# A change to a kernel

A Trainium2 kernel in Tile for eight cores. Each change is traced through the code before it is run; then its result is given, and at the end why.

## The inputs

From the reference program:

~~~python
kernel_name = 'mk_sandwich_d1_jaxref_r4_20619d'
~~~

The reference program's inputs, by name, type and shape, before any split over the cores:

~~~text
L0_attn_hidden_states: bfloat16 [2, 2048, 256]
L0_attn_wq: bfloat16 [256, 1024]
L0_attn_wk: bfloat16 [256, 1024]
L0_attn_wv: bfloat16 [256, 1024]
L0_attn_wo: bfloat16 [1024, 256]
L0_attn_rel_bias: bfloat16 [32, 16]
L0_ffn_gate_w: bfloat16 [8, 256]
L0_ffn_gate_b: bfloat16 [8]
L0_ffn_expert_w: bfloat16 [8, 256, 256]
L0_ffn_expert_b: bfloat16 [8, 256]
~~~

## The kernel

This version passes the check below. Parts that the changes do not touch are left out, as marked.

~~~python
import math
import numpy as np
from concourse import bass, mybir
from concourse.kernels.custom_comms.mesh import (
    tile_mesh_allgather_device,
    tile_mesh_alltoall_device,
)
from concourse.masks import make_identity
F32 = mybir.dt.float32
F16 = mybir.dt.float16
BF16 = mybir.dt.bfloat16
I32 = mybir.dt.int32
# ... lines 13 to 15 left out
GROUPS = [list(range(8))]
EPS = 1e-5
# ... lines 18 to 36 left out
def kernel(tc, ins, outs):
# ... lines 38 to 49 left out
    from contextlib import ExitStack
    with ExitStack() as st:
        const = st.enter_context(tc.tile_pool(name="const", bufs=1))
        work = st.enter_context(tc.tile_pool(name="work", bufs=2))
        ptp = st.enter_context(tc.tile_pool(name="ptp", bufs=16))
        PS = bass.MemoryType.PSUM
        ps_acc = st.enter_context(tc.tile_pool(name="ps_acc", bufs=1, space=PS))
        ps_m = st.enter_context(tc.tile_pool(name="ps_m", bufs=2, space=PS))
        scores_pool = ExitStack()
        ps_s = scores_pool.enter_context(tc.tile_pool(name="ps_s", bufs=2, space=PS))
        ET = mybir.EngineType
        st.enter_context(
            tc.manual_schedule(engines={ET.PE, ET.Activation, ET.DVE, ET.SP, ET.Pool})
        )
        x_own = const.tile([128, 4, 256], BF16, name="x_own")
        def load_own(s):
            nc.sync.dma_start(
                out=x_own[:, s, :], in_=x_flat[bass.ds(pid * 128 + s * 1024, 128), :]
            )
        w_s = {}
        def load_w(n, w):
            t = const.tile([128, 2, 128], BF16, name="w_" + n)
            nc.sync.dma_start(
                out=t[:],
                in_=w[:, bass.ds(pid * 128, 128)].rearrange("(k p) f -> p k f", p=128),
# ... lines 75 to 77 left out
        load_own(1)
        rb = const.tile([32, 2], BF16, name="rb")
        nc.sync.dma_start(out=rb[:], in_=relb[:, bass.ds(pid * 2, 2)])
        load_w("k", wk)
        load_w("q", wq)
        load_w("v", wv)
        load_own(2)
        load_own(3)
        oh = const.tile([32, 513], BF16, name="oh")
        nc.scalar.dma_start(out=oh[:], in_=onehot[:, :])
        wz = const.tile([128, 512], BF16, name="wz")
        nc.vector.memset(wz[:], 0.0)
        eps_t = const.tile([128, 1], F32, name="eps_t")
        nc.vector.memset(eps_t[:], EPS)
        ident = const.tile([128, 128], F16, name="ident")
        make_identity(nc, ident[:])
        jflip = const.tile([128, 128], BF16, name="jflip")
        nc.gpsimd.memset(jflip[:], 0.0)
        nc.gpsimd.affine_select(
            out=jflip[:], in_=jflip[:], compare_op=ALU.not_equal, fill=1.0,
            base=-127, pattern=[[1, 128]], channel_multiplier=1,
        )
        identb = const.tile([128, 128], BF16, name="identb")
        nc.vector.tensor_copy(identb[:], ident[:])
        ones_f = const.tile([128, 1], F32, name="ones_f")
        nc.vector.memset(ones_f[:], 1.0)
        ones_h = const.tile([128, 1], F16, name="ones_h")
        nc.vector.memset(ones_h[:], 1.0)
        eb_s = const.tile([128, 8 * 256], BF16, name="eb_s")
        row0 = const.tile([128, 128], BF16, name="row0")
        wo_s = const.tile([128, 8, 256], BF16, name="wo_s")
        ew_s = const.tile([128, 8, 2, 256], BF16, name="ew_s")
        gw_s = const.tile([8, 256], BF16, name="gw_s")
        gb_s = const.tile([128, 8], BF16, name="gb_s")
        def late_loads():
            nc.sync.dma_start(out=wo_s[:], in_=wo.rearrange("(r p) d -> p r d", p=128))
            nc.sync.dma_start(
                out=ew_s[:], in_=ew.rearrange("e (h p) d -> p e h d", p=128)
            )
            nc.sync.dma_start(out=gw_s[:], in_=gate_w[:, :])
            nc.sync.dma_start(out=gb_s[:], in_=gate_b[None, :].to_broadcast([128, 8]))
            nc.gpsimd.memset(eb_s[:], 0.0)
            nc.sync.dma_start(
                out=eb_s[0:1, :], in_=eb.rearrange("e o -> (e o)")[None, :]
            )
            nc.gpsimd.memset(row0[:], 0.0)
            nc.gpsimd.memset(row0[0:1, :], 1.0)
        def rsqrt_act(dst, var):
            sd = work.tile([128, 1], F32, name="rs_sd")
            nc.scalar.activation(sd[:], var, ACT.Sqrt, bias=eps_t[:])
            nc.vector.reciprocal(dst, sd[:])
        def rsqrt_seed(dst, var, eps=EPS):
            v = work.tile([128, 1], F32, name="rs_v")
            h = work.tile([128, 1], F32, name="rs_h")
            nc.vector.tensor_scalar(v[:], var, eps, None, ALU.add)
            nc.vector.tensor_scalar(
                dst.bitcast(I32), v[:].bitcast(I32), -0.5, float(0x5F3759DF), ALU.mult, ALU.add
            )
            nc.vector.tensor_scalar(h[:], v[:], -0.5, None, ALU.mult)
            return h
        def rsqrt_newton(dst, h):
            t = work.tile([128, 1], F32, name="rs_t")
            for _ in range(3):
                nc.vector.scalar_tensor_tensor(
                    t[:], dst, h[:, 0:1], dst, ALU.mult, ALU.mult
                )
                nc.vector.scalar_tensor_tensor(dst, t[:], 1.5, dst, ALU.add, ALU.mult)
                yield
        def ln_stats(src, tag):
            stt = work.tile([128, 6], F32, name="l_st" + tag)
            mv = work.tile([128, 2], F32, name="l_mv" + tag)
            rs = work.tile([128, 1], F32, name="l_rs" + tag)
            nc.vector.bn_stats(stt[:], src)
            nc.vector.bn_aggr(mv[:], stt[:])
            return mv, rs
        def ln_apply(dst, src, mv, rs):
            nc.vector.tensor_scalar(
                dst, src, mv[:, 0:1], rs[:], ALU.subtract, ALU.mult
            )
        c_far = const.tile([128, 2], F32, name="c_far")
# ... lines 158 to 164 stand in the diff
            nc.sync.dma_start(out=scratch[:, :], in_=eb2[:])
            for h in range(2):
# ... lines 167 to 173 stand in the diff
                    oh[:, 512:513], start=True, stop=True,
                )
# ... lines 176 to 182 stand in the diff
        xall = [const.tile([128, 8, 256], F16, name=f"xall{s}") for s in range(4)]
        stats = {}
        def tok_stats(s):
            stats[s] = ln_stats(x_own[:, s, :], f"x{s}")
        def tok_rs(s):
            mv, rs = stats[s]
            rsqrt_act(rs[:], mv[:, 1:2])
        xns = {}
        def tok_norm(s):
            mv, rs = stats[s]
            xns[s] = work.tile([128, 256], F16, name="p_xn")
            ln_apply(xns[s][:], x_own[:, s, :], mv, rs)
        def tok_send(s):
            pt = ps_m.tile([128, 2, 128], F16, name="misc")
            for k in range(2):
                nc.tensor.transpose(
                    pt[:, k, :], xns[s][:, k * 128 : (k + 1) * 128], ident[:]
                )
            nc.vector.tensor_copy(xs[s][:], pt[:])
            tile_mesh_allgather_device(
                tc, xall[s][:], xs[s][:].rearrange("p k t -> p (k t)"),
                "R P F -> S P R F", replica_groups=GROUPS,
            )
        def tok_background(s):
            tok_stats(s)
            yield
            mv, rs = stats[s]
            h = rsqrt_seed(rs[:], mv[:, 1:2])
            yield
            yield from rsqrt_newton(rs[:], h)
# ... lines 213 to 218 stand in the diff
                dst = ps_s.tile([128, 2, 512], F32, name="S")[:, 0, :]
            for _ in range(n):
                nc.tensor.matmul(dst, wz[:, 0:128], wz[:], start=True, stop=True)
        KT, QT, VL, VR = {}, {}, {}, {}
        for b in range(2):
            KT[b] = const.tile([128, 2048], F16, name=f"kt_{b}")
            QT[b] = const.tile([128, 2048], F16, name=f"qt_{b}")
            VL[b] = const.tile([128, 16, 2, 65], BF16, name=f"vl_{b}")
            VR[b] = const.tile([128, 16, 2, 65], BF16, name=f"vr_{b}")
            nc.gpsimd.memset(VL[b][:, :, :, 64:65], 1.0)
        def xslice(s, j):
# ... lines 230 to 235 stand in the diff
            pp = ps_m.tile([128, 256], F32, name="misc")
            for k in range(2):
                nc.tensor.matmul(
                    pp[:], w_s[n][:, k, :], xslice(s, j)[:, :, k, :],
                    start=k == 0, stop=k == 1,
                )
# ... lines 242 to 248 stand in the diff
            for t in range(2):
                for k in range(2):
                    nc.tensor.matmul(
# ... lines 252 to 266 stand in the diff
        def scores(b, qc, kp):
            s = ps_s.tile([128, 2, 512], F32, name="S")
            for j in range(2):
                kt = kp * 2 + j
                for h in range(2):
                    r = slice(h * 64, h * 64 + 64)
                    nc.tensor.matmul(
                        s[:, h, j * 256 : (j + 1) * 256],
                        KT[b][r, kt * 128 : (kt + 1) * 128],
                        QT[b][r, qc * 256 : (qc + 1) * 256],
                        start=True, stop=True,
                    )
            return s
        def expo(s):
            p = ptp.tile([128, 2, 512], BF16, name="P")
            nc.scalar.activation(p[:], s[:], ACT.Exp)
            return p
        def band(qc, kp, p):
            for j in range(2):
                kt = kp * 2 + j
                blocks = [q for q in (2 * qc, 2 * qc + 1) if abs(q - kt) <= 1]
                if blocks:
                    lo = j * 256 + (blocks[0] - 2 * qc) * 128
                    w = 128 * len(blocks)
                    c0 = (blocks[0] - kt) * 128 + 128
                    nc.vector.tensor_tensor(
                        p[:, :, lo : lo + w], p[:, :, lo : lo + w], et[:, :, c0 : c0 + w],
                        ALU.mult,
                    )
        def av(b, qc, kp, p, accs, first, last):
            for j in range(2):
                kt = kp * 2 + j
                for h in range(2):
                    for qb in range(2):
                        V = VR if kt - (2 * qc + qb) >= 2 else VL
                        c = (h * 2 + qb) * 65
                        for half in range(2):
                            r = slice(half * 64, half * 64 + 64)
                            nc.tensor.matmul(
                                accs[half][:, c : c + 65],
                                p[r, h, j * 256 + qb * 128 : j * 256 + (qb + 1) * 128],
                                V[b][r, kt, h, :],
                                start=first and j == 0 and h == 0 and qb == 0,
                                stop=last and j == 1,
                                skip_group_check=True,
                            )
        def finish(b, qc, accs):
            tmp = work.tile([128, 260], F32, name="f_tmp")
            nc.vector.tensor_copy(tmp[:], accs[0][:, 0:260])
            sm = work.tile([128, 2, 2, 65], F32, name="f_sum")
            nc.vector.tensor_tensor(
                sm[:].rearrange("p h q d -> p (h q d)"), tmp[:], accs[1][:, 0:260], ALU.add
            )
            yield
            i = (b * 8 + qc) * 4
            r = rall[:, i : i + 4]
            nc.vector.reciprocal(r, sm[:, :, :, 64].rearrange("p h q -> p (h q)"))
            o = work.tile([128, 2, 2, 64], BF16, name="f_o")
            nc.vector.tensor_tensor(
                o[:].rearrange("p q h d -> p h q d"),
                sm[:, :, :, 0:64],
                r.rearrange("p (h q) -> p h q", h=2)[:, :, :, None].to_broadcast([128, 2, 2, 64]),
                ALU.mult,
# ... lines 330 to 335 stand in the diff
                nc.tensor.transpose(
                    pt[:, qb * 128 : (qb + 1) * 128],
# ... lines 338 to 343 stand in the diff
            )
            if qc % 4 == 3:
                tile_mesh_alltoall_device(
                    tc, recvs[s][:], sends[s][:], replica_groups=GROUPS
                )
        x1 = const.tile([128, 4, 256], F32, name="x1")
        x2T = const.tile([128, 4, 2, 128], F16, name="x2T")
# ... lines 351 to 378 stand in the diff
            yield from rsq(mv, rs)
            xn = work.tile([128, 256], F16, name="po_xn")
# ... lines 381 to 409 stand in the diff
        def expert_prep(e):
            pt = ps_m.tile([128, 2, 256], BF16, name="misc")
            for k in range(2):
                for h in range(2):
                    nc.tensor.transpose(
                        pt[:, k, h * 128 : (h + 1) * 128],
# ... lines 416 to 459 stand in the diff
            nc.vector.tensor_tensor(d[:], top[:, 0:1], top[:, 1:2], ALU.subtract)
            dgap[b] = d
        nratio, epsg = {}, {}
        def gate_values(b):
# ... lines 464 to 469 stand in the diff
            nc.vector.reciprocal(rg[:], g[:])
            nratio[b] = const.tile([128, 1], F32, name=f"g_ratio{b}")
            epsg[b] = const.tile([128, 1], F32, name=f"g_eps{b}")
            nc.vector.scalar_tensor_tensor(
                nratio[b][:], th[:], -1.0, rg[:], ALU.add, ALU.mult
            )
            nc.vector.scalar_tensor_tensor(
                epsg[b][:], rg[:], 4 * EPS, rg[:], ALU.mult, ALU.mult
            )
# ... lines 479 to 489 stand in the diff
                    dst, x2T[:, s, k, :], ewT[:, k, sl], start=k == 0, stop=False
                )
# ... lines 492 to 504 stand in the diff
            nc.scalar.activation(dummy[:], ones_f[:], func)
        ge0 = const.tile([128, 2, 2, 256], F32, name="ge0")
        ge2 = const.tile([128, 8, 256], F32, name="ge2")
        ge3 = const.tile([128, 2, 256], F32, name="ge3")
        y = const.tile([128, 4, 256], F32, name="y")
        ymv = const.tile([128, 4, 2], F32, name="ymv")
        yrs = const.tile([128, 4], F32, name="yrs")
        def mix(s, ga, gb):
            nc.vector.scalar_tensor_tensor(
                y[:, s, :], gb, nratio[s // 2][:, 0:1], ga, ALU.mult, ALU.subtract
            )
        def mix_stats(s):
            stt = work.tile([128, 6], F32, name="y_st")
            nc.vector.bn_stats(stt[:], y[:, s, :])
            nc.vector.bn_aggr(ymv[:, s, :], stt[:])
        def out_row(s, eng):
            b = s // 2
            if eng is nc.gpsimd:
                nb = work.tile([128, 1], F32, name="y_nb")
                eng.tensor_tensor(nb[:], ymv[:, s, 0:1], yrs[:, s : s + 1], ALU.mult)
                eng.tensor_scalar(nb[:], nb[:], -1.0, 0.0, ALU.mult, ALU.add)
                eng.tensor_scalar(
                    y[:, s, :], y[:, s, :], yrs[:, s : s + 1], nb[:], ALU.mult, ALU.add
                )
            else:
                eng.tensor_scalar(
                    y[:, s, :], y[:, s, :], ymv[:, s, 0:1], yrs[:, s : s + 1],
                    ALU.subtract, ALU.mult,
                )
            eng.tensor_tensor(fin[b][:, s % 2, :], x1[:, s, :], y[:, s, :], ALU.subtract)
        def store(s, src):
            nc.sync.dma_start(
                out=out_flat[s * 1024 : (s + 1) * 1024, :].rearrange(
                    "(r p) d -> p r d", p=128
                ),
                in_=src,
            )
        warm(8)
        tok_stats(0)
        tok_rs(0)
        tok_norm(0)
        tok_stats(1)
        tok_send(0)
        warm(3)
        tok_rs(1)
        tok_norm(1)
        tok_send(1)
# ... lines 552 to 585 stand in the diff
        order += [(1, 7, k) for k in range(7, -1, -1)]
# ... lines 587 to 609 stand in the diff
                    yield from hidden0()
        def do_av():
            nonlocal na, accs
            b, qc, kp = av_order[na]
            if na % 8 == 0:
# ... lines 615 to 630 stand in the diff
            if i >= hold:
                for _ in range(2):
                    if na < N and where[av_order[na]] <= i - (2 if i >= 24 else 5):
                        g = do_av()
                        if g:
                            new.append(g)
                            hold = i + 2
# ... lines 638 to 719 stand in the diff
        ysd = work.tile([128, 2], F32, name="y_sd")
        nc.scalar.activation(ysd[:], ymv[:, 2:4, 1], ACT.Sqrt, bias=epsg[1][:])
        nc.vector.reciprocal(yrs[:, 2:4], ysd[:])
        out_row(2, nc.vector)
        out_row(3, nc.vector)
        outs_t = [fall[1][:], fall[2][:]]
        with tc.collective(replica_groups=GROUPS, shared_outs=outs_t, sems=2) as cc:
            incs = [
                cc.remote_dma_broadcast_einops(
                    outs_t[i], fin[1][:, i, :], remote_sem=cc.sems[i],
                    repeat="R P F -> S P R F",
                )
                for i in range(2)
            ]
            for i in range(2):
                cc.wait_inc(cc.sems[i], incs[i], acquire=[outs_t[i]])
        for i in range(2):
            store(2 + i, fall[1 + i][:])
~~~

## The check

Each version is built for the chip and then run in the instruction-level simulator with its race detector on. The run must end, and the outputs must be finite and agree with the reference within bounds. A version can fail by a data race, a semaphore race, a deadlock, NaN or inf, wrong values, a read of memory that it has not written, or a refusal by the build. The simulator fills memory that was never written with NaN and refuses most reads of bytes that still belong to an earlier tile. Tile gives a tile its slot at its first write; tiles of one tag take their slots in the order in which the code first writes them, while other ready work may be reordered; a deadlock over slots is found when the kernel is built. The race detector takes semaphore waits and drains, with what follows from them, as order. Queue order serves between TensorE's matmuls and transposes, except in the row-tile case below; on another engine it does not order a compute instruction's write after an earlier compute instruction's read, whatever the distance. It also counts as data races, when nothing orders them, two engines on one PSUM bank and 32-partition quadrant, reads included; two matmuls from different row tiles of one tiling mode into one bank and quadrant; and two Pool instructions in which different Q7 cores both read or both write the same 16 partitions, the cores being counted from each operand's start partition. A wait on an engine's compute instruction covers its earlier compute instructions. Most reads of SBUF or PSUM bytes last written under another tensor's name are refused, padding included.

## Change 1, to the kernel above

~~~diff
--- before.py
+++ after.py
@@ -158,7 +158,7 @@
         et = const.tile([128, 2, 384], BF16, name="et")
         hk = const.tile([128, 2, 384], BF16, name="hk")
         def bias_table_a():
-            pb = ps_m.tile([128, 512], F32, name="misc")
+            pb = ps_acc.tile([128, 512], F32, name="acc0")
             nc.tensor.matmul(pb[0:2, :], rb[:], oh[:, 0:512], start=True, stop=True)
             eb2 = const.tile([2, 512], BF16, name="eb2")
             nc.scalar.activation(eb2[:], pb[0:2, :], ACT.Exp)
@@ -167,7 +167,7 @@
                 base = scratch[h, 0:384]
                 ap = bass.AP(tensor=base.tensor, offset=base.offset, ap=[[1, 128], [1, 384]])
                 nc.sync.dma_start(out=hk[:, h, :], in_=ap)
-            pc = ps_m.tile([128, 512], F32, name="misc")
+            pc = ps_m.tile([128, 256], F32, name="misc")
             for h in range(2):
                 nc.tensor.matmul(
                     pc[:, h : h + 1], rb[:, h : h + 1].to_broadcast([32, 128]),
@@ -176,7 +176,7 @@
             nc.scalar.activation(c_far[:], pc[:, 0:2], ACT.Exp)
         def bias_table_b():
             for h in range(2):
-                pf = ps_m.tile([128, 512], F32, name="misc")
+                pf = ps_acc.tile([128, 512], F32, name=f"acc{h}")
                 nc.tensor.matmul(pf[:, 0:384], jflip[:], hk[:, h, :], start=True, stop=True)
                 nc.vector.tensor_copy(et[:, h, :], pf[:, 0:384])
         xs = [const.tile([128, 2, 128], F16, name=f"xs{s}") for s in range(4)]
@@ -213,6 +213,7 @@
             tok_norm(s)
             yield
             yield
+            yield from take()
             tok_send(s)
         def warm(n, dst=None):
             if dst is None:
@@ -230,6 +231,12 @@
             return xall[s][:, 2 * j : 2 * j + 2, :].rearrange(
                 "p r (k t) -> p r k t", k=2
             )
+        later = []
+        room = [True]
+        def take():
+            while not room[0]:
+                yield
+            room[0] = False
         def proj(n, s, j, eng=None):
             b, o = s // 2, (s % 2) * 1024 + j * 256
             dst = (KT if n == "k" else QT)[b][:, o : o + 256]
@@ -242,7 +249,7 @@
             if eng is nc.scalar:
                 nc.scalar.copy(dst, pp[:])
             else:
-                nc.vector.tensor_copy(dst, pp[:])
+                later.append(lambda: nc.vector.tensor_copy(dst, pp[:]))
         def proj_v(s, j):
             b, t0 = s // 2, (s % 2) * 8 + j * 2
             pv = ps_m.tile([128, 2, 128], F32, name="misc")
@@ -252,15 +259,20 @@
                         pv[:, t, :], xslice(s, j)[:, t, k, :], w_s["v"][:, k, :],
                         start=k == 0, stop=k == 1,
                     )
-            nc.vector.tensor_copy(
-                VL[b][:, t0 : t0 + 2, :, 0:64],
-                pv[:].rearrange("p t (h d) -> p t h d", h=2),
-            )
-            for h in range(2):
-                nc.gpsimd.tensor_scalar(
-                    VR[b][:, t0 : t0 + 2, h, :], VL[b][:, t0 : t0 + 2, h, :],
-                    c_far[:, h : h + 1], 0.0, ALU.mult, ALU.add,
-                )
+            def evac():
+                nc.vector.tensor_copy(
+                    VL[b][:, t0 : t0 + 2, :, 0:64],
+                    pv[:].rearrange("p t (h d) -> p t h d", h=2),
+                )
+                for h in range(2):
+                    nc.gpsimd.tensor_scalar(
+                        VR[b][:, t0 : t0 + 2, h, :], VL[b][:, t0 : t0 + 2, h, :],
+                        c_far[:, h : h + 1], 0.0, ALU.mult, ALU.add,
+                    )
+            later.append(evac)
+        def flush():
+            while later:
+                later.pop(0)()
         rall = const.tile([128, 64], F32, name="rall")
         sends = [const.tile([128, 8, 128], BF16, name=f"send{s}") for s in range(4)]
         recvs = [const.tile([128, 8, 128], BF16, name=f"recv{s}") for s in range(4)]
@@ -330,6 +342,7 @@
             )
             yield
             yield
+            yield from take()
             s = b * 2 + qc // 4
             pt = ps_m.tile([128, 256], BF16, name="misc")
             for qb in range(2):
@@ -338,6 +351,8 @@
                     o[:, qb].rearrange("p h d -> p (h d)"),
                     identb[:],
                 )
+            if b * 8 + qc < 15:
+                yield
             q8 = (qc % 4) * 2
             nc.vector.tensor_copy(
                 sends[s][:, q8 : q8 + 2, :].rearrange("p r t -> p (r t)"), pt[:]
@@ -351,28 +366,60 @@
         psums = const.tile([128, 4, 2], F32, name="psums")
         pall = [const.tile([128, 8, 2], F32, name=f"pall{b}") for b in range(2)]
         pmine = [const.tile([128, 2], F32, name=f"pmine{b}") for b in range(2)]
-        def post(s, tail):
-            b = s // 2
+        def out_proj(s):
             po = ps_m.tile([128, 256], F32, name="misc")
             for r in range(8):
                 nc.tensor.matmul(
                     po[:], recvs[s][:, r, :], wo_s[:, r, :], start=r == 0, stop=r == 7
                 )
-                if r % 2 == 1:
-                    yield
+            return po
+        def pool_tokens(s, xn):
+            bank = ps_m.tile([128, 512], F16, name="misc")
+            pt = bank[:, 0:256].rearrange("p (k t) -> p k t", k=2)
+            pq = bank[:, 256:260].bitcast(F32)
+            for k in range(2):
+                nc.tensor.matmul(
+                    pq[:, k : k + 1], xn[:, k * 128 : (k + 1) * 128], ones_h[:],
+                    start=True, stop=True,
+                )
+            for k in range(2):
+                nc.tensor.transpose(pt[:, k, :], xn[:, k * 128 : (k + 1) * 128], ident[:])
+            return pq, pt
+        def pool_share(s, pq, pt):
+            b = s // 2
+            if s % 2 == 0:
+                nc.vector.tensor_copy(psums[:, s, :], pq)
+            else:
+                nc.vector.tensor_tensor(pmine[b][:], pq, psums[:, s - 1, :], ALU.add)
+                tile_mesh_allgather_device(
+                    tc, pall[b][:], pmine[b][:], "R P F -> S P R F", replica_groups=GROUPS
+                )
+            nc.vector.tensor_copy(x2T[:, s, :, :], pt)
+        def residual(s, po, rs):
+            nc.vector.scalar_tensor_tensor(
+                x1[:, s, :], po[:], rs[:, 0:1], x_own[:, s, :], ALU.mult, ALU.add
+            )
+        def shift(s, mv, rs):
+            c = work.tile([128, 1], F32, name="po_c")
+            nc.vector.tensor_tensor(c[:], mv[:, 0:1], rs[:], ALU.mult)
+            nc.vector.tensor_scalar(
+                x1[:, s, :], x1[:, s, :], c[:, 0:1], None, ALU.subtract
+            )
+        def post(s):
             def rsq(mv, rs):
-                if tail:
-                    rsqrt_act(rs[:], mv[:, 1:2])
-                    return
                 h = rsqrt_seed(rs[:], mv[:, 1:2])
                 yield
                 yield from rsqrt_newton(rs[:], h)
+            yield from take()
+            pp = out_proj(s)
+            yield
+            po = work.tile([128, 256], F32, name="po_s")
+            nc.vector.tensor_copy(po[:], pp[:])
+            yield
             mva, rsa = ln_stats(po[:], "a")
             yield
             yield from rsq(mva, rsa)
-            nc.vector.scalar_tensor_tensor(
-                x1[:, s, :], po[:], rsa[:, 0:1], x_own[:, s, :], ALU.mult, ALU.add
-            )
+            residual(s, po, rsa)
             yield
             mv, rs = ln_stats(x1[:, s, :], "b")
             yield
@@ -381,29 +428,12 @@
             ln_apply(xn[:], x1[:, s, :], mv, rs)
             yield
             yield
-            pq = ps_m.tile([128, 2], F32, name="misc")
-            for k in range(2):
-                nc.tensor.matmul(
-                    pq[:, k : k + 1], xn[:, k * 128 : (k + 1) * 128], ones_h[:],
-                    start=True, stop=True,
-                )
-            pt = ps_m.tile([128, 2, 128], F16, name="misc")
-            for k in range(2):
-                nc.tensor.transpose(pt[:, k, :], xn[:, k * 128 : (k + 1) * 128], ident[:])
-            if s % 2 == 0:
-                nc.vector.tensor_copy(psums[:, s, :], pq[:])
-            else:
-                nc.vector.tensor_tensor(pmine[b][:], pq[:], psums[:, s - 1, :], ALU.add)
-                tile_mesh_allgather_device(
-                    tc, pall[b][:], pmine[b][:], "R P F -> S P R F", replica_groups=GROUPS
-                )
-            nc.vector.tensor_copy(x2T[:, s, :, :], pt[:])
-            yield
-            c = work.tile([128, 1], F32, name="po_c")
-            nc.vector.tensor_tensor(c[:], mva[:, 0:1], rsa[:], ALU.mult)
-            nc.vector.tensor_scalar(
-                x1[:, s, :], x1[:, s, :], c[:, 0:1], None, ALU.subtract
-            )
+            yield from take()
+            pq, pt = pool_tokens(s, xn)
+            yield
+            pool_share(s, pq, pt)
+            yield
+            shift(s, mva, rsa)
         ewT = const.tile([128, 2, 8 * 256], BF16, name="ewT")
         gwT = const.tile([128, 2, 8], F32, name="gwT")
         gbz = const.tile([128, 8], F32, name="gbz")
@@ -416,44 +446,48 @@
                         ew_s[:, e, h, k * 128 : (k + 1) * 128],
                         identb[:],
                     )
-            nc.vector.tensor_copy(ewT[:, :, e * 256 : (e + 1) * 256], pt[:])
+            later.append(
+                lambda: nc.vector.tensor_copy(ewT[:, :, e * 256 : (e + 1) * 256], pt[:])
+            )
         def gate_prep():
             pt = ps_m.tile([128, 2, 8], BF16, name="misc")
             for k in range(2):
                 nc.tensor.transpose(
                     pt[:, k, :], gw_s[:, k * 128 : (k + 1) * 128], identb[0:8, 0:8]
                 )
-            nc.vector.tensor_scalar(gwT[:], pt[:], 1.0 / 2048, None, ALU.mult)
-            nc.vector.memset(gbz[:], 0.0)
-            nc.vector.tensor_copy(gbz[0:1, :], gb_s[0:1, :])
+            def evac():
+                nc.vector.tensor_scalar(gwT[:], pt[:], 1.0 / 2048, None, ALU.mult)
+                nc.vector.memset(gbz[:], 0.0)
+                nc.vector.tensor_copy(gbz[0:1, :], gb_s[0:1, :])
+            later.append(evac)
         idxs, dgap = {}, {}
-        def gating(b):
+        def gate_sums(b):
             ps = work.tile([128, 2], F32, name="g_ps")
             nc.vector.tensor_reduce(
                 ps[:], pall[b][:].rearrange("p r k -> p k r"), mybir.AxisListType.X, ALU.add
             )
-            yield
+            return ps
+        def gate_mm(ps):
             pg = ps_m.tile([128, 2, 8], F32, name="misc")
-            p1, pl = pg[:, 0, :], pg[:, 1, :]
-            nc.tensor.matmul(p1[0:1, :], ones_f[:], gbz[:], start=True, stop=False)
+            nc.tensor.matmul(pg[0:1, 0, :], ones_f[:], gbz[:], start=True, stop=False)
             for k in range(2):
                 nc.tensor.matmul(
-                    p1[0:1, :], ps[:, k : k + 1], gwT[:, k, :], start=False, stop=k == 1
+                    pg[0:1, 0, :], ps[:, k : k + 1], gwT[:, k, :], start=False, stop=k == 1
                 )
             for k in range(2):
                 nc.tensor.matmul(
-                    pl, ps[:, k : k + 1].to_broadcast([128, 128]), gwT[:, k, :],
+                    pg[:, 1, :], ps[:, k : k + 1].to_broadcast([128, 128]), gwT[:, k, :],
                     start=k == 0, stop=k == 1,
                 )
-            yield
+            return pg
+        def gate_top(b, pg):
             top1 = work.tile([1, 8], F32, name="g_top1")
             idx = const.tile([1, 8], U32, name=f"g_idx{b}")
-            nc.vector.max(top1[:], p1[0:1, :])
-            nc.vector.max_index(idx[:], top1[:], p1[0:1, :])
+            nc.vector.max(top1[:], pg[0:1, 0, :])
+            nc.vector.max_index(idx[:], top1[:], pg[0:1, 0, :])
             idxs[b] = idx
-            yield
             lg = work.tile([128, 8], F32, name="g_lg")
-            nc.vector.tensor_tensor(lg[:], pl, gb_s[:], ALU.add)
+            nc.vector.tensor_tensor(lg[:], pg[:, 1, :], gb_s[:], ALU.add)
             top = const.tile([128, 8], F32, name=f"g_top{b}")
             nc.vector.max(top[:], lg[:])
             d = const.tile([128, 1], F32, name=f"g_d{b}")
@@ -464,6 +498,7 @@
             th = work.tile([128, 1], F32, name="g_th")
             nc.scalar.activation(th[:], dgap[b][:], ACT.Tanh, scale=0.5)
             yield
+            yield
             g = work.tile([128, 1], F32, name="g_g")
             nc.vector.tensor_scalar(g[:], th[:], 1.0, None, ALU.add)
             rg = work.tile([128, 1], F32, name="g_rg")
@@ -479,11 +514,10 @@
         fin = [const.tile([128, 2, 256], BF16, name=f"fin{b}") for b in range(2)]
         fall = [const.tile([128, 8, 512], BF16, name="fall0")]
         fall += [const.tile([128, 8, 256], BF16, name=f"fall{s}") for s in (2, 3)]
-        def load_experts(eng, b):
-            return [
-                eng.value_load(idxs[b][0:1, i : i + 1], min_val=0, max_val=7)
-                for i in range(2)
-            ]
+        def load_experts(engines, b):
+            return nc.values_load_multi_w_load_instructions(
+                idxs[b][0:1, 0:2], engines=engines, min_val=0, max_val=7
+            )[1]
         def expert_mm(dst, s, sl):
             for k in range(2):
                 nc.tensor.matmul(
@@ -492,13 +526,14 @@
             nc.tensor.matmul(dst, row0[:], eb_s[:, sl], start=False, stop=True)
         hid = const.tile([128, 2, 2, 256], F32, name="hid")
         def hidden0():
-            es = load_experts(nc.tensor, 0)
+            es = load_experts([ET.PE], 0)
             for s in range(2):
                 for j in range(2):
+                    yield from take()
                     ph = ps_m.tile([128, 256], F32, name="misc")
                     expert_mm(ph[:], s, bass.ds(es[j] * 256, 256))
+                    yield
                     nc.vector.tensor_copy(hid[:, s, j, :], ph[:])
-                    yield
                     yield
         dummy = const.tile([128, 1], F32, name="dummy")
         def preload(func):
@@ -552,34 +587,33 @@
         bias_table_a()
         proj("k", 0, 0, nc.scalar)
         proj("q", 0, 0)
+        flush()
         proj("k", 0, 1, nc.scalar)
         before = {
             0: [("k", 0, 2)], 1: [("k", 0, 3)], 2: [("q", 0, 1)],
             5: [("k", 1, 0)], 6: [("k", 1, 1)], 7: [("k", 1, 2)], 8: [("k", 1, 3)],
         }
-        after = {
-            1: [lambda: proj_v(0, 0)], 2: [lambda: proj_v(0, 1)],
-            3: [bias_table_b, lambda: proj_v(0, 2)], 4: [lambda: proj_v(0, 3)],
-            8: [lambda: proj_v(1, 0)], 9: [lambda: proj_v(1, 1)],
-            10: [lambda: proj_v(1, 2)], 11: [lambda: proj_v(1, 3)],
-            13: [lambda: proj("q", 0, 2)], 20: [lambda: proj("q", 0, 3)],
-            23: [lambda: proj("q", 1, 0)], 29: [lambda: proj("q", 1, 1)],
-            35: [lambda: proj("q", 1, 2)], 41: [lambda: proj("q", 1, 3)],
-            17: [gate_prep],
-        }
+        after = {}
         def put(i, f):
             after.setdefault(i, []).append(f)
+        for i, j in enumerate((1, 2, 3, 4)):
+            put(j, lambda i=i: proj_v(0, i))
+        for j in range(4):
+            put(8 + j, lambda j=j: proj_v(1, j))
+        put(17, gate_prep)
+        for n, i in enumerate((13, 20, 25, 32, 40, 48)):
+            put(i, lambda n=n: proj("q", (n + 2) // 4, (n + 2) % 4))
         proj_list = [lambda: proj("q", 2, 0)]
         for s in (2, 3):
             for j in range(4):
                 proj_list.append(lambda s=s, j=j: proj("k", s, j))
                 proj_list.append(lambda s=s, j=j: proj_v(s, j))
         for n, f in enumerate(proj_list):
-            put(28 + 2 * n, f)
+            put(27 + 2 * n, f)
         for n in range(7):
-            put(66 + 6 * n, lambda n=n: proj("q", 2 + (n + 1) // 4, (n + 1) % 4))
+            put(67 + 7 * n, lambda n=n: proj("q", 2 + (n + 1) // 4, (n + 1) % 4))
         for e in range(8):
-            put(46 + 4 * e, lambda e=e: expert_prep(e))
+            put(62 + 2 * e, lambda e=e: expert_prep(e))
         order = [(0, q, k) for h in range(2) for q in range(2) for k in range(4 * h, 4 * h + 4)]
         order += [(0, q, k) for q in range(2, 8) for k in range(8)]
         order += [(1, q, k) for q in range(7) for k in range(8)]
@@ -587,23 +621,28 @@
         av_order = [(0, q, k) for q in range(2) for k in range(8)] + order[16:]
         where = {o: i for i, o in enumerate(order)}
         P = {}
-        bg, bands = [], []
+        bg, bands, fill = [], [], []
         na = 0
         hold = 5
         accs = None
         def chunk_done(b, qc, accs):
             yield from finish(b, qc, accs)
-            if qc % 4 == 3:
-                s = b * 2 + qc // 4
-                if s == 3:
-                    return
+            s = b * 2 + qc // 4
+            if qc % 4 == 3 and s < 3:
                 for _ in range(8):
                     yield
-                yield from post(s, False)
+                yield from post(s)
                 if s == 1:
                     for _ in range(8):
                         yield
-                    yield from gating(0)
+                    ps = gate_sums(0)
+                    yield
+                    yield
+                    yield from take()
+                    pg = gate_mm(ps)
+                    yield
+                    gate_top(0, pg)
+                    yield
                     yield
                     yield from gate_values(0)
                     yield
@@ -615,16 +654,17 @@
                 accs = [ps_acc.tile([128, 512], F32, name=f"acc{i}") for i in range(2)]
             av(b, qc, kp, P.pop((b, qc, kp)), accs, na % 8 == 0, na % 8 == 7)
             na += 1
-            if na % 8 == 0:
-                g = chunk_done(b, qc, accs)
-                next(g, None)
-                return g
-            return None
+            return chunk_done(b, qc, accs) if na % 8 == 0 else None
         N = len(order)
         S = {0: scores(*order[0])}
         for i in range(N):
+            while i >= 4 and bands:
+                band(*bands.pop(0))
+            flush()
+            room[0] = True
             for a in before.get(i, ()):
                 proj(*a)
+                room[0] = False
             if i + 1 < N:
                 S[i + 1] = scores(*order[i + 1])
             new = []
@@ -638,82 +678,90 @@
                             break
             b, qc, kp = order[i]
             P[order[i]] = p = expo(S.pop(i))
-            for f in after.get(i, ()):
-                f()
             bands.append((qc, kp, p))
-            while i >= 3 and bands:
-                band(*bands.pop(0))
             bg = [g for g in bg if next(g, StopIteration) is not StopIteration]
             bg = new + bg
+            fill += after.get(i, ())
+            if fill and room[0]:
+                fill.pop(0)()
+            if i == 3:
+                bias_table_b()
             if i == 12:
                 late_loads()
             if i == 14:
                 bg.append(tok_background(2))
-            if i == 20:
+            if i == 19:
                 bg.append(tok_background(3))
         for g in bg:
             for _ in g:
                 pass
+        while bands:
+            band(*bands.pop(0))
         while na < N:
             g = do_av()
-        scores_pool.close()
-        ps_t = st.enter_context(tc.tile_pool(name="ps_t", bufs=1, space=PS))
+        def experts_mm(h, s, es, e0=0):
+            for e in es:
+                expert_mm(h[:, e - e0, :], s, slice(e * 256, (e + 1) * 256))
         preload(ACT.Gelu)
         for s in range(2):
             nc.scalar.activation(ge0[:, s], hid[:, s], ACT.Gelu)
-        def experts_mm(h, s, lo, hi):
-            for e in range(lo, hi):
-                expert_mm(h[:, e, :], s, slice(e * 256, (e + 1) * 256))
-        h2 = ps_t.tile([128, 8, 256], F32, name="h")
-        experts_mm(h2, 2, 0, 3)
-        for _ in g:
-            pass
-        experts_mm(h2, 2, 3, 8)
-        for i in range(4):
-            nc.scalar.activation(
-                ge2[:, 2 * i : 2 * i + 2, :], h2[:, 2 * i : 2 * i + 2, :], ACT.Gelu
-            )
+        for i in range(2):
+            h2 = ps_s.tile([128, 2, 512], F32, name="S")
+            h2 = h2[:].rearrange("p a (e o) -> p (a e) o", o=256)
+            experts_mm(h2, 2, range(4 * i, 4 * i + 4), 4 * i)
+            for j in (0, 2):
+                nc.scalar.activation(
+                    ge2[:, 4 * i + j : 4 * i + j + 2, :], h2[:, j : j + 2, :], ACT.Gelu
+                )
+            if i == 0:
+                for _ in g:
+                    pass
         preload(ACT.Sqrt)
+        scores_pool.close()
+        ps_t = st.enter_context(tc.tile_pool(name="ps_t", bufs=1, space=PS))
+        h3 = ps_t.tile([128, 8, 256], F32, name="h")
         for s in range(2):
             mix(s, ge0[:, s, 0, :], ge0[:, s, 1, :])
         for s in range(2):
             mix_stats(s)
-        hs = [rsqrt_seed(yrs[:, s : s + 1], ymv[:, s, 1:2], epsg[0][:, 0:1]) for s in range(2)]
-        for _ in zip(*(rsqrt_newton(yrs[:, s : s + 1], hs[s]) for s in range(2))):
-            pass
+        ysd = work.tile([128, 2], F32, name="y_sd")
+        nc.scalar.activation(ysd[:], ymv[:, 0:2, 1], ACT.Sqrt, bias=epsg[0][:])
+        po = out_proj(3)
+        warm(10, ps_acc.tile([128, 512], F32, name="acc0")[:])
+        mva, rsa = ln_stats(po[:], "a")
+        rsqrt_act(rsa[:], mva[:, 1:2])
+        residual(3, po, rsa)
+        nc.vector.reciprocal(yrs[:, 0:2], ysd[:])
+        mv, rs = ln_stats(x1[:, 3, :], "b")
+        rsqrt_act(rs[:], mv[:, 1:2])
+        preload(ACT.Gelu)
+        xn = work.tile([128, 256], F16, name="po_xn")
+        ln_apply(xn[:], x1[:, 3, :], mv, rs)
         for s in range(2):
             out_row(s, nc.gpsimd)
-        h3 = ps_t.tile([128, 8, 256], F32, name="h")
-        for i, _ in enumerate(post(3, True)):
-            if i == 3:
-                warm(6, h3[:, 0:2, :].rearrange("p a b -> p (a b)"))
-        preload(ACT.Gelu)
+        pool_share(3, *pool_tokens(3, xn))
+        shift(3, mva, rsa)
         tile_mesh_allgather_device(
             tc, fall[0][:], fin[0][:].rearrange("p i d -> p (i d)"), "R P F -> S P R F",
             replica_groups=GROUPS,
         )
         for s in range(2):
             store(s, fall[0][:, :, s * 256 : (s + 1) * 256])
-        experts_mm(h3, 3, 0, 4)
-        gt = gating(1)
-        next(gt)
-        next(gt)
-        experts_mm(h3, 3, 4, 8)
-        next(gt)
-        es_a = load_experts(nc.scalar, 1)
-        es_v = load_experts(nc.vector, 1)
-        for _ in gt:
-            pass
+        experts_mm(h3, 3, range(2))
+        pg = gate_mm(gate_sums(1))
+        experts_mm(h3, 3, range(2, 8))
+        gate_top(1, pg)
+        es = load_experts([ET.Activation, ET.DVE], 1)
         for _ in gate_values(1):
             pass
         h3f = h3[:].rearrange("p e o -> p (e o)")
         ge2f = ge2[:].rearrange("p e o -> p (e o)")
         for j in range(2):
             nc.scalar.activation(
-                ge3[:, j, :], h3f[:, bass.ds(es_a[j] * 256, 256)], ACT.Gelu
+                ge3[:, j, :], h3f[:, bass.ds(es[j] * 256, 256)], ACT.Gelu
             )
         preload(ACT.Sqrt)
-        mix(2, ge2f[:, bass.ds(es_v[0] * 256, 256)], ge2f[:, bass.ds(es_v[1] * 256, 256)])
+        mix(2, ge2f[:, bass.ds(es[0] * 256, 256)], ge2f[:, bass.ds(es[1] * 256, 256)])
         mix_stats(2)
         mix(3, ge3[:, 0, :], ge3[:, 1, :])
         mix_stats(3)
~~~

### Trace

Step 1. The main hunks, in order:
- `bias_table_a`: `pb` moves to `ps_acc` tag `acc0`; `pc` shrinks to 256 columns, tag `misc`.
- `bias_table_b`: `pf` moves to tags `acc0`/`acc1`.
- `tok_background`: `take()` before `tok_send`.
- New `later`, `room`, `take`.
- `proj`: the vector copy is deferred into `later`.
- `proj_v`: the VL copy and the two VR writes are deferred; `flush` is new.
- `finish`: `take()`, and a yield between transpose and copy.
- `post` is split into `out_proj`, `pool_tokens`, `pool_share`, `residual`, `shift`; `pq` and `pt` share one `misc` bank.
- `expert_prep` and `gate_prep`: deferred copies.
- `gating` is split; `pg` is indexed directly.
- `load_experts`: multi-engine load; `hidden0`: `take()`.
- Schedule: `flush()`, `after`, new `put` indices.
- `chunk_done` and `do_av`: the generator is no longer advanced on creation.
- Main loop: `fill` queue, at most one item per trip; bands move to the top of the trip; `bias_table_b` at i == 3.
- Tail: h2 in two `S` tiles, one `ps_t` tile h3, reordered norm of token block 3, new gating order.

Step 2. PSUM space. `S` is [128, 2, 512] F32, 4096 bytes or two banks, times 2 bufs: 4 banks. `acc0` and `acc1`: 2 banks. `misc`: 2 banks. The total is 8 of 8. After `scores_pool.close()`, h3 is 8 × 256 × 4 = 8192 bytes, the 4 freed banks. It fits.

Step 3. `acc0`/`acc1` reuse. `pb` is read by the Exp into `eb2`. `pf` for h = 0 and 1 is written at i == 3 and read by `tensor_copy(et...)`. The first `do_av` needs `i >= hold` with `hold = 5`, so the attention accumulators come later in the code and take the slots after those reads. No cycle appears here.

Step 4. Do the closures bind late? In `proj`, `dst` and `pp` are locals of one call; in `proj_v`, `b`, `t0` and `pv` likewise; in `expert_prep`, `e` and `pt`. The loop lambdas use default arguments. Each deferred copy reads its own tile.

Step 5. Is K and Q in place before `scores`? `scores(order[i + 1])` is emitted in trip i, after `flush()`. Before the loop, k(0,0) and k(0,1) are copied by ScalarE and q(0,0) is flushed. Trip 0 projects k(0,2), and trip 1 flushes it before order[2] = (0,0,2). Trip 1 projects k(0,3), flushed in trip 2 before order[3]. Trip 2 projects q(0,1), flushed in trip 3 before order[4] = (0,1,0). k(1,0) of trip 5 is flushed in trip 6; order[8] = (0,0,4) is scored in trip 7. k(1,3) of trip 8 is flushed in trip 9; order[11] is scored in trip 10. The early K and Q are in time.

Step 6. Bands: `while i >= 4 and bands: band(*bands.pop(0))` at the top. Trip 4 handles p of trips 0 to 3, after `et` was written in trip 3. The first `av` is in trip 5. Each later p is banded one trip after its Exp, while `av` lags by at least 2. These are ordered.

Step 7. When are V tiles projected? `put(j, lambda i=i: proj_v(0, i))` puts v(0,0), v(0,1), v(0,2), v(0,3) at trips 1, 2, 3, 4. The loop does `fill += after.get(i, ())` and then `if fill and room[0]: fill.pop(0)()`. `room[0]` becomes True at the top, and `for a in before.get(i, ())` sets it False wherever `before` has an entry: trips 0, 1, 2, 5, 6, 7, 8. By hand:
- Trip 1: v(0,0) queued, room False, nothing popped.
- Trip 2: v(0,1) queued, room False.
- Trip 3: v(0,2) queued, room True, v(0,0) popped.
- Trip 4: v(0,3) queued, v(0,1) popped. The queue holds v(0,2), v(0,3).
- Trips 5, 6, 7, 8: k(1,0) to k(1,3) in `before`, room False, nothing popped. v(1,0) joins in trip 8.
- Trip 9: v(0,2) popped at last, its `evac` flushed at the top of trip 10.

Step 8. When is V read? `do_av` runs if `where[av_order[na]] <= i - (2 if i >= 24 else 5)`. In trip 5, na = 0, where 0 <= 0: (0,0,0), V tiles 0 and 1, flushed in trip 4. In trip 6: (0,0,1), V tiles 2 and 3, popped in trip 4 and flushed in trip 5. In trip 7: na = 2, `av_order[2]` = (0,0,2), where 2 <= 2 holds, so `av` is emitted. It reads `V[b][r, kt, h, :]` for kt = 4 and 5.

Step 9. Who writes those bytes before trip 7? With qc = 0 and kt = 4, `kt - (2 * qc + qb)` is 4 or 3, so `V = VR`. The only writer of `VR[0][:, 4:6]` is the `gpsimd.tensor_scalar` in the `evac` of `proj_v(0, 2)`. The memset covers only VL column 64. Nothing else writes VR. Trip 7 therefore reads VR[0] tiles 4 and 5 three trips before their write enters the code. Does anything delay `av`? `hold` is still 5, since no chunk has ended, and `do_av` has no test on V. Tile derives a dependency from accesses already traced, so the later write is ordered after this read, not before. Trip 8 repeats it with kp 3, kt = 6 and 7. The matmul's moving operand is memory never written, filled with NaN.

Step 10. `take()` in the final drain spins for ever if `room[0]` stays False. Chunk 14 ends in trip 121, starts in 122 and takes in 125. `post(2)` starts in trip 110 and wants its second `take` in 125; the chunk is ahead in `bg`, so it takes in 126 and `pool_share` follows in 127. Only `shift` is left for the drain. No endless loop.

Step 11. Accumulators: a chunk ending in trip i sets `hold = i + 2`. Its generator is first advanced in trip i + 1, so `finish` reads both banks before trip i + 2 writes new ones. In `pool_tokens`, the `pq` matmuls precede the transposes in one bank; the transposes write other columns, and nothing accumulates into `pq` afterwards. The Trainium skill says a transpose clears has_written bits, not data, so `pq` stands.

Step 12. Weighing. The first fault is the trip 7 `av` on VR[0][:, 4:6], fixed by emission order and so present on every schedule. It should be met as a read of never-written memory; if that read were let through, NaN would follow in the accumulators. The rest inspected closes. The forecast is a read of unwritten memory.

Verdict before the run: it reads memory that it has not written, or goes out of bounds (chance of passing: 4 in 100).

### Result

The version read memory that it had not written, or went out of bounds.

~~~text
concourse.bass_interp.WorkerFailure: Worker process crashed during simulation: 1 (exit code 1), 2 (exit code 1), 3 (exit code 1), 4 (exit code 1), 5 (exit code 1), 6 (exit code 1), 7 (exit code 1), 8 (exit code 1)
Worker 1 raised RuntimeError: Attempt to read data for sbuf tensor vr_0_171 (id: 39) accessed memory that's uninitialized
(The other workers' errors are in this exception's `raised`, and on stderr.)
~~~

## Trying a fix

Steps 7 to 9 found it: `vr_0` in the message is `VR[0]`, unwritten when trip 7 reads it. With `do_av` left as it is, a repair must emit `proj_v(0, 2)` by trip 5 and `proj_v(0, 3)` by trip 6; dropping the reservation behind `proj(*a)` leaves both at trips 3 and 4.

~~~diff
--- before.py
+++ after.py
@@ -665,5 +665,4 @@
             for a in before.get(i, ()):
                 proj(*a)
-                room[0] = False
             if i + 1 < N:
                 S[i + 1] = scores(*order[i + 1])
~~~

Each V projection is now emitted in its `put` trip and flushed one trip later, ahead of its `av`. Trips 1, 2 and 8 hold two `misc` tiles, which the two slots carry, since `flush()` empties both first and no `take()` runs before trip 20. Later fill items slip by one trip at most and meet their deadlines. The remaining risk is a fault in the reordered tail or the register loads that the early crash hid. Chance of passing: 85 in 100.

The patched version passed the check.

The run confirms the cure in the simulator (not run on a chip), without timing the claimed deadlines. It gives up spacing in trips 1, 2 and 8; pairing K entries of `before` could serve instead. "by trip 5 and `proj_v(0, 3)` by trip 6" is one trip strict each. "emitted in its `put` trip" fails for `proj_v(3, 0)`, 47 to 48. "slip by one trip at most" fails: the last Q goes from 109 to 111.

## Why change 1 failed

Tile orders conflicting accesses by the code's emission order, so a write that the code emits after a read of the same bytes is never placed ahead of it, and the checker refuses most reads of unwritten bytes. Before the change no queue stood between plan and emission: `for f in after.get(i, ()): f()` ran each V projection in its own trip, with its copies. `do_av` has no test on V and relied on that. A chip would be harmed too: the matmul would take whatever SBUF held (not run). The deleted line also fed a later fault, read from the code and shown by no run: the backlog pushed `proj("q", 0, 2)` to trip 15, after that trip's `scores(*order[16])` had read its columns.

The trace in hindsight. Steps 7 to 9 decided it, and their queue counts recompute. Step 5 claims only "The early K and Q are in time", and stops at order[11]. Carried on, the failing version's queue pops `proj_v(0, 3)` in 10, `proj_v(1, 0)` to `proj_v(1, 3)` in 11 to 14, and q(0,2) in 15, one trip after the latest that would serve `scores` in trip 15. So step 12's "The rest inspected closes" left a second unwritten read, of `QT[0]`, unfound; the patched version does not have it, since q(0,2) is popped in 13 and flushed in 14. Step 10's trips 125 to 127 recount, and the patched version's pass agrees that the drain ends.

To carry over. When fixed-trip work becomes a queue gated by a shared flag, run the queue trip by trip until the backlog clears, and compare each producer's flush with the trip in which its consumer is emitted, for every operand that the queue feeds.
